# First hand-synchronised five-engine version of the layernorm, fake-quantised attention and top-2 expert FFN kernel

A Trainium2 kernel in raw Bass, reviewed for correctness before it was run.

## The reference

~~~python
import numpy as np
import jax
import jax.numpy as jnp
def _softmax(x, axis=-1):
    return jax.nn.softmax(x, axis=axis)
def _gelu(x):
    return jax.nn.gelu(x, approximate=True)
def _silu(x):
    return jax.nn.silu(x)
def _sigmoid(x):
    return jax.nn.sigmoid(x)
def _layernorm(x, axis=-1, eps=1e-05):
    m = jnp.mean(x, axis=axis, keepdims=True)
    v = jnp.var(x, axis=axis, keepdims=True)
    return (x - m) / jnp.sqrt(v + eps)
def _scatter_add(tgt, idx, src, axis=0):
    return tgt.at[idx].add(src)
def _segment_sum(src, seg, n):
    return jax.ops.segment_sum(src, seg, n)
kernel_name = 'mk_xattn_ffn_d1_seqx_r4_184825'
def setup_inputs(seed: int=0):
    np.random.seed(seed)
    _w = jnp.asarray
    def _rec_inputs():
        import jax
        import jax.numpy as jnp
        _rk = jax.random.key(seed)
        x = -0.000125 + 0.9999 * jax.random.normal(jax.random.fold_in(_rk, 1), (2, 512, 1024), jnp.float32)
        _lenS = 512 - jax.random.randint(jax.random.fold_in(_rk, 7), (2,), 0, max(1, 512 // 4) + 1, jnp.int32)
        _lenS2 = 1024 - jax.random.randint(jax.random.fold_in(_rk, 8), (2,), 0, max(1, 1024 // 4) + 1, jnp.int32)
        _ctx_4096P = jax.random.normal(jax.random.fold_in(_rk, 11), (2, 16, 1024), jnp.float32)
        _ctx_4096c = jax.random.dirichlet(jax.random.fold_in(_rk, 511), 0.3 * jnp.ones((16,), jnp.float32), (2, 1024))
        _ctx_4096t = jnp.einsum('bsk,bkd->bsd', _ctx_4096c, _ctx_4096P)
        _ctx_4096t = _ctx_4096t * jax.lax.rsqrt(jnp.mean(jnp.square(_ctx_4096t)) + 1e-12) * 0.953939
        ctx_4096 = -5.72187e-05 + 0.999849 * (_ctx_4096t + 0.3 * jax.random.normal(jax.random.fold_in(_rk, 611), (2, 1024, 1024), jnp.float32))
        return (x, ctx_4096)
    x, ctx_4096 = _rec_inputs()
    def _L0_xattn_setup():
        import jax, jax.numpy as jnp
        import numpy as np
        QMIN = 0.0
        QMAX = 255.0
        def fake_quant(x, scale, zp):
            s = scale.reshape(())
            z = zp.reshape(())
            q = jnp.clip(jnp.round(x / s + z), QMIN, QMAX)
            return (q - z) * s
        key = jax.random.key(seed)
        k1, k2 = jax.random.split(key)
        B, M, K, N = (4, 512, 1024, 1024)
        x1 = jax.random.normal(k1, (B, M, K), dtype=jnp.float32)
        x2 = jax.random.normal(k2, (B, K, N), dtype=jnp.float32)
        x1_scale = jnp.full((1,), 8.0 / 255.0, dtype=jnp.float32)
        x1_zp = jnp.full((1,), 128.0, dtype=jnp.float32)
        x2_scale = jnp.full((1,), 8.0 / 255.0, dtype=jnp.float32)
        x2_zp = jnp.full((1,), 128.0, dtype=jnp.float32)
        return {'x1': x1, 'x2': x2, 'x1_scale': x1_scale, 'x1_zp': x1_zp, 'x2_scale': x2_scale, 'x2_zp': x2_zp}
    _L0_xattn_all = _L0_xattn_setup()
    _L0_xattn_in = {k: v for k, v in _L0_xattn_all.items() if k in ('x1_scale', 'x1_zp', 'x2_scale', 'x2_zp')}
    del _L0_xattn_all
    def _L0_ffn_setup():
        import jax, jax.numpy as jnp
        import numpy as np
        B, S, D = (4, 512, 1024)
        NUM_EXPERTS, TOP_K = (3, 2)
        def _expert_outputs(h, w1, b1, w2, b2):
            pre = jnp.einsum('bsd,edf->ebsf', h, w1) + b1[:, None, None, :]
            act = jnp.stack([jnp.tanh(pre[0]), jax.nn.gelu(pre[1], approximate=False), jax.nn.silu(pre[2])])
            return jnp.einsum('ebsf,efd->ebsd', act, w2) + b2[:, None, None, :]
        key = jax.random.key(seed)
        ks = jax.random.split(key, 8)
        scale_in = 1.0 / np.sqrt(D)
        scale_gate = 1.0 / np.sqrt(D + 1)
        return {'h': jax.random.normal(ks[0], (B, S, D), dtype=jnp.float32), 'gate_w': jax.random.uniform(ks[1], (D + 1, NUM_EXPERTS), minval=-scale_gate, maxval=scale_gate, dtype=jnp.float32), 'gate_b': jnp.zeros((NUM_EXPERTS,), dtype=jnp.float32), 'w1': jax.random.uniform(ks[2], (NUM_EXPERTS, D, D), minval=-scale_in, maxval=scale_in, dtype=jnp.float32), 'b1': jnp.zeros((NUM_EXPERTS, D), dtype=jnp.float32), 'w2': jax.random.uniform(ks[3], (NUM_EXPERTS, D, D), minval=-scale_in, maxval=scale_in, dtype=jnp.float32), 'b2': jnp.zeros((NUM_EXPERTS, D), dtype=jnp.float32)}
    _L0_ffn_all = _L0_ffn_setup()
    _L0_ffn_in = {k: v for k, v in _L0_ffn_all.items() if k in ('gate_w', 'gate_b', 'w1', 'b1', 'w2', 'b2')}
    del _L0_ffn_all
    return {'x': x, 'ctx_4096': ctx_4096, 'L0_xattn_x1_scale': _L0_xattn_in['x1_scale'], 'L0_xattn_x1_zp': _L0_xattn_in['x1_zp'], 'L0_xattn_x2_scale': _L0_xattn_in['x2_scale'], 'L0_xattn_x2_zp': _L0_xattn_in['x2_zp'], 'L0_ffn_gate_w': _L0_ffn_in['gate_w'], 'L0_ffn_gate_b': _L0_ffn_in['gate_b'], 'L0_ffn_w1': _L0_ffn_in['w1'], 'L0_ffn_b1': _L0_ffn_in['b1'], 'L0_ffn_w2': _L0_ffn_in['w2'], 'L0_ffn_b2': _L0_ffn_in['b2']}
def reference(x, ctx_4096, L0_xattn_x1_scale, L0_xattn_x1_zp, L0_xattn_x2_scale, L0_xattn_x2_zp, L0_ffn_gate_w, L0_ffn_gate_b, L0_ffn_w1, L0_ffn_b1, L0_ffn_w2, L0_ffn_b2):
    import jax
    import jax.numpy as jnp
    def _L0_xattn_ref(x1, x2, x1_scale, x1_zp, x2_scale, x2_zp):
        import jax, jax.numpy as jnp
        import numpy as np
        QMIN = 0.0
        QMAX = 255.0
        def fake_quant(x, scale, zp):
            s = scale.reshape(())
            z = zp.reshape(())
            q = jnp.clip(jnp.round(x / s + z), QMIN, QMAX)
            return (q - z) * s
        q1 = fake_quant(x1, x1_scale, x1_zp)
        q2 = fake_quant(x2, x2_scale, x2_zp)
        return jnp.matmul(q1, q2)
    def _L0_ffn_ref(h, gate_w, gate_b, w1, b1, w2, b2):
        import jax, jax.numpy as jnp
        import numpy as np
        B, S, D = (4, 512, 1024)
        NUM_EXPERTS, TOP_K = (3, 2)
        def _expert_outputs(h, w1, b1, w2, b2):
            pre = jnp.einsum('bsd,edf->ebsf', h, w1) + b1[:, None, None, :]
            act = jnp.stack([jnp.tanh(pre[0]), jax.nn.gelu(pre[1], approximate=False), jax.nn.silu(pre[2])])
            return jnp.einsum('ebsf,efd->ebsd', act, w2) + b2[:, None, None, :]
        b, s, d = h.shape
        vision_len = int(s * 0.3)
        text_strength = jnp.mean(jnp.abs(h[:, vision_len:, :]), axis=(1, 2), keepdims=True)
        vision_strength = jnp.mean(jnp.abs(h[:, :vision_len, :]), axis=(1, 2), keepdims=True)
        modality_ratio = text_strength / (vision_strength + 1e-08)
        modality_ratio = jnp.broadcast_to(modality_ratio, (b, s, 1))
        router_input = jnp.concatenate([h, modality_ratio], axis=-1)
        gate_logits = router_input @ gate_w + gate_b
        gate_scores = jax.nn.softmax(gate_logits, axis=-1)
        top_val, top_idx = jax.lax.top_k(gate_scores, TOP_K)
        top_val = top_val / (jnp.sum(top_val, axis=-1, keepdims=True) + 1e-08)
        expert_out = _expert_outputs(h, w1, b1, w2, b2)
        moe_out = jnp.zeros_like(h)
        batch_idx = jnp.arange(b)
        for i in range(TOP_K):
            j = top_idx[:, 0, i]
            out_i = expert_out[j, batch_idx]
            moe_out = moe_out + top_val[..., i:i + 1] * out_i
        return moe_out
    x = x + _L0_xattn_ref(_layernorm(x, axis=-1), ctx_4096, L0_xattn_x1_scale, L0_xattn_x1_zp, L0_xattn_x2_scale, L0_xattn_x2_zp)
    x = x + _L0_ffn_ref(_layernorm(x, axis=-1), L0_ffn_gate_w, L0_ffn_gate_b, L0_ffn_w1, L0_ffn_b1, L0_ffn_w2, L0_ffn_b2)
    return x
_drawn_inputs = setup_inputs
def setup_inputs(seed=0):
    import zlib
    import numpy as np
    out = dict(_drawn_inputs(seed))
    spreads = {'L0_ffn_gate_b': (0.0, 0.8), 'L0_ffn_b1': (0.0, 0.8), 'L0_ffn_b2': (0.0, 2.0)}
    factors = {'L0_ffn_gate_w': 8.0, 'L0_ffn_w1': 8.0, 'L0_ffn_w2': 8.0}
    for name, (base, spread) in spreads.items():
        noise = np.random.default_rng([zlib.crc32(name.encode()), seed]).standard_normal(out[name].shape)
        drawn = base * np.exp(spread * noise) if base else spread * noise
        out[name] = jnp.asarray(drawn.astype(out[name].dtype))
    for name, factor in factors.items():
        out[name] = (out[name] * factor).astype(out[name].dtype)
    return out
~~~

## The kernel

A first version; none has passed the check yet.

The kernel fuses both layers into one program with explicit semaphores on all five engines. Attention runs on centred integer codes in bf16, with the zero-point terms restored as a row term and a column term. The FFN loads only the two experts chosen per batch, splits each fp32 operand into a rounded high part and a low remainder, and sums three fp32r products per tile. Weights stream through an eight-slot ring while the second batch's layernorm, routing and attention are fitted around the first batch's work.

~~~python
from contextlib import ExitStack
import concourse.bass as bass
from concourse import mybir
B, S, D = 2, 512, 1024
KC = 1024
P = 128
NE = 3
TOP_K = 2
VISION = int(S * 0.3)
LN_EPS = 1e-5
QC = 128.0
TT = S // P
KT = D // P
H = D // 2
PAIRS = B * TOP_K
UNITS = 4
CH = 4
RAW = 8
CTXN = B * KT
ALU = mybir.AluOpType
ACT = mybir.ActivationFunctionType
AX = mybir.AxisListType
F32 = mybir.dt.float32
F32R = mybir.dt.float32r
BF16 = mybir.dt.bfloat16
U8 = mybir.dt.uint8
I32 = mybir.dt.int32
EXPERT_ACT = [ACT.Tanh, ACT.Gelu, ACT.Silu]
def build(nc, x, ctx_in, s1, z1, s2, z2, gate_w, gate_b, w1, b1, w2, b2, out):
    x_v = x.rearrange("b (t p) d -> (b t) p d", p=P)
    out_v = out.rearrange("b (t p) d -> (b t) p d", p=P)
    ctx_v = ctx_in.rearrange("b (k p) n -> (b k) p n", p=P)
    w1_v = w1.rearrange("e (k p) n -> p (e k) n", p=P)
    w2_v = w2.rearrange("e (k p) n -> p (e k) n", p=P)
    b1_v = b1.rearrange("e (f p) -> (e f) p", p=P)
    with ExitStack() as st:
        at = [(nc.sbuf_base + 63) // 64 * 64]
        def sb(name, shape, dt, offset=None):
            size = {F32: 4, F32R: 4, I32: 4, BF16: 2, U8: 1}[dt]
            for n in shape[1:]:
                size *= n
            here = at[0] if offset is None else offset
            if offset is None:
                at[0] += (size + 31) // 32 * 32
            return nc.alloc_sbuf_tensor_at(name, shape, dt, offset=here)
        def sem(name):
            return st.enter_context(nc.semaphore(name))
        w_hi, w_lo = [], []
        w_slot = []
        for i in range(2):
            w_slot.append(at[0])
            w_hi.append(sb(f"w_hi{i}", [P, KT, H], F32R))
            w_lo.append(sb(f"w_lo{i}", [P, KT, H], F32R))
        raw = sb("raw", [P, RAW, D], F32)
        xres = sb("xres", [P, B * TT, D], F32)
        hT_hi = sb("hT_hi", [P, KT, S], F32R)
        hT_lo = sb("hT_lo", [P, KT, S], F32R)
        act_at = at[0]
        act_hi = sb("act_hi", [P, KT, S], F32R)
        act_lo = sb("act_lo", [P, KT, S], F32R)
        hbuf = sb("hbuf", [P, 2, D], F32)
        b2row = hbuf[:, 0, :]
        scratch = sb("scratch", [P, 2, H], F32)
        ctxq = [sb(f"ctxq{b}", [P, KT, D], BF16, act_at + b * KT * D * 2) for b in range(B)]
        o = w_slot[1]
        q1T = sb("q1T", [P, KT, S], BF16, o); o += KT * S * 2
        q1 = sb("q1", [P, TT, D], BF16, o); o += TT * D * 2
        q1u = sb("q1u", [P, 2, D], U8, o); o += 2 * D
        ctxu = sb("ctxu", [P, 4, D], U8, o); o += 4 * D
        ybuf = sb("ybuf", [P, 2, D], F32, o); o += 2 * D * 4
        ident = sb("ident", [P, P], F32)
        ident_b = sb("ident_b", [P, P], BF16)
        ones = sb("ones", [P, P], F32)
        ones_b = sb("ones_b", [P, P], BF16)
        vis_text = sb("vis_text", [P, 2, TT], F32)
        gw = sb("gw", [P, KT, 4], F32)
        gw_hi = sb("gw_hi", [P, KT, 4], F32R)
        gw_lo = sb("gw_lo", [P, KT, 4], F32R)
        gw_last = sb("gw_last", [P, NE], F32)
        gb = sb("gb", [P, NE], F32)
        b1n = sb("b1n", [NE * KT, P], F32)
        b1T = sb("b1T", [P, NE * KT], F32)
        qp = sb("qp", [P, 4], F32)
        qc = sb("qc", [P, 8], F32)
        inv1, inv2, s12, d1, d2, c1, cd, kd = (qc[:, i:i + 1] for i in range(8))
        bn = sb("bn", [P, TT, 2, 6], F32)
        mv = sb("mv", [P, TT, 2], F32)
        var = sb("var", [P, TT], F32)
        std = sb("std", [P, TT], F32)
        rt = sb("rt", [P, 3, TT], F32)
        rstd = sb("rstd", [P, TT], F32)
        rowsum = sb("rowsum", [P, B * TT], F32)
        rterm = sb("rterm", [P, B * TT], F32)
        absum = sb("absum", [P, B * TT], F32)
        vt = sb("vt", [P, 2, TT], F32)
        vts = sb("vts", [P, 2], F32)
        ratio = sb("ratio", [P, 3], F32)
        gbias = sb("gbias", [P, NE], F32)
        lg = sb("lg", [P, NE, TT], F32)
        ex = sb("ex", [P, NE, TT], F32)
        sc = sb("sc", [P, NE, TT], F32)
        sel = sb("sel", [P, 8, TT], F32)
        pick = sb("pick", [1, 8], F32)
        expert = sb("expert", [1, PAIRS], I32)
        gate = sb("gate", [P, PAIRS * TT], F32)
        ps = st.enter_context(nc.psum_tensor("ps", [P, 8, 512], F32))
        x_in = [sem(f"x_in{t}") for t in range(TT)]
        raw_in = [sem(f"raw_in{i}") for i in range(RAW)]
        small_in = sem("small_in")
        b2_in = sem("b2_in")
        raw_done = sem("raw_done")
        const_ready = sem("const_ready")
        qc_ready = sem("qc_ready")
        gw_ready = sem("gw_ready")
        dve_step = sem("dve_step")
        act_step = sem("act_step")
        var_ready = sem("var_ready")
        std_ready = sem("std_ready")
        q1u_ready = sem("q1u_ready")
        q1_ready = sem("q1_ready")
        q1T_ps = sem("q1T_ps")
        q1T_ready = sem("q1T_ready")
        ctxq_ready = sem("ctxq_ready")
        attn_done = sem("attn_done")
        rterm_ready = sem("rterm_ready")
        col_ready = sem("col_ready")
        xcol_ready = sem("xcol_ready")
        y_ready = sem("y_ready")
        x1_ready = sem("x1_ready")
        h_ready = sem("h_ready")
        hT_ps = sem("hT_ps")
        hT_hi_ready = sem("hT_hi_ready")
        hT_lo_ready = sem("hT_lo_ready")
        abs_ready = sem("abs_ready")
        vt_ready = sem("vt_ready")
        ratio_ps = sem("ratio_ps")
        logit_ps = sem("logit_ps")
        exp_in = sem("exp_in")
        exp_ready = sem("exp_ready")
        sel_ready = sem("sel_ready")
        b1T_ps = sem("b1T_ps")
        b1T_ready = sem("b1T_ready")
        w_hi_ready = sem("w_hi_ready")
        g1_done = sem("g1_done")
        act_ready = sem("act_ready")
        act_lo_ready = sem("act_lo_ready")
        g2_done = sem("g2_done")
        y2_done = sem("y2_done")
        b2_used = sem("b2_used")
        out_done = sem("out_done")
        SMALL = 8
        def raw_chunk(n):
            return raw[:, n, :].rearrange("p (k n) -> p k n", k=2)
        block = st.enter_context(nc.Block())
        @block.sync
        def _(sp):
            for b in range(B):
                for t in range(TT):
                    sp.dma_start(xres[:, b * TT + t, :], x_v[b * TT + t]).then_inc(x_in[t], 16)
            for c in range(CTXN):
                if c >= RAW:
                    sp.wait_ge(raw_done, c - RAW + 1)
                sp.dma_start(raw[:, c % RAW, :], ctx_v[c]).then_inc(raw_in[c % RAW], 16)
            with sp.Fori(0, PAIRS) as p:
                sp.wait_ge(sel_ready, p + 1)
                e = sp.value_load(expert[0:1, bass.ds(p, 1)], min_val=0, max_val=NE - 1)
                for j in range(UNITS):
                    w_v = w1_v if j < 2 else w2_v
                    for g in range(CH):
                        n = CH * j + g
                        sp.wait_ge(raw_done, p * (UNITS * CH) + (CTXN + n - RAW + 1))
                        sp.dma_start(raw_chunk(n % RAW),
                                     w_v[:, bass.ds(e * KT + 2 * g, 2), (j % 2) * H:(j % 2 + 1) * H],
                                     ).then_inc(raw_in[n % RAW], 16)
                    if j == 0:
                        sp.wait_ge(b2_used, p * TT)
                        sp.dma_start(b2row, b2[bass.ds(e, 1), :].to_broadcast([P, D])).then_inc(b2_in, 16)
        @block.gpsimd
        def _(pool):
            nc.gpsimd.memset(ones[:], 1.0).then_inc(const_ready, 1)
            nc.gpsimd.memset(ones_b[:], 1.0).then_inc(const_ready, 1)
            nc.gpsimd.memset(gw[:], 0.0).then_inc(const_ready, 1)
            pool.wait_ge(const_ready, 3)
            nc.gpsimd.affine_select(out=ident[:], in_=ones[:], compare_op=ALU.is_equal, fill=0.0, base=0,
                                    pattern=[[-1, P]], channel_multiplier=1).then_inc(const_ready, 1)
            nc.gpsimd.affine_select(out=ident_b[:], in_=ones_b[:], compare_op=ALU.is_equal, fill=0.0, base=0,
                                    pattern=[[-1, P]], channel_multiplier=1).then_inc(const_ready, 1)
            nc.gpsimd.affine_select(out=vis_text[:, 0, :], in_=ones[:, 0:TT], compare_op=ALU.is_ge, fill=0.0,
                                    base=VISION - 1, pattern=[[-P, TT]], channel_multiplier=-1
                                    ).then_inc(const_ready, 1)
            nc.gpsimd.affine_select(out=vis_text[:, 1, :], in_=ones[:, 0:TT], compare_op=ALU.is_ge, fill=0.0,
                                    base=-VISION, pattern=[[P, TT]], channel_multiplier=1
                                    ).then_inc(const_ready, 1)
            for b in range(B):
                for k in range(KT):
                    c = b * KT + k
                    pool.wait_ge(raw_done, c + 1)
                    nc.gpsimd.tensor_scalar(ctxq[b][:, k, :], ctxu[:, c % 4, :], -QC, 1.0, ALU.add, ALU.mult
                                            ).then_inc(ctxq_ready, 1)
                for t in range(TT):
                    if t == 0:
                        pool.wait_ge(col_ready, 2 * b + 2)
                    pool.wait_ge(q1u_ready, b * TT + t + 1)
                    xt = xres[:, b * TT + t, :]
                    nc.gpsimd.tensor_tensor(xt, xt, scratch[:].rearrange("p a n -> p (a n)"), ALU.add
                                            ).then_inc(xcol_ready, 1)
            for b in range(B):
                for m in range(2 * TT):
                    pool.wait_ge(y2_done, (TOP_K * b + TOP_K - 1) * 2 * TT + m + 1)
                    t, c = b * TT + m % TT, (m // TT) * H
                    pool.dma_start(out_v[t, :, c:c + H], xres[:, t, c:c + H]).then_inc(out_done, 16)
            pool.wait_ge(out_done, 16 * B * 2 * TT)
        @block.scalar
        def _(act):
            with nc.allow_non_contiguous_dma(reason="small operands"):
                act.dma_start(qp[:, 0:1], s1.to_broadcast([P, 1])).then_inc(small_in, 16)
                act.dma_start(qp[:, 1:2], z1.to_broadcast([P, 1])).then_inc(small_in, 16)
                act.dma_start(qp[:, 2:3], s2.to_broadcast([P, 1])).then_inc(small_in, 16)
                act.dma_start(qp[:, 3:4], z2.to_broadcast([P, 1])).then_inc(small_in, 16)
                act.wait_ge(const_ready, 3)
                act.dma_start(gw[:, :, 0:NE], gate_w[0:D, :].rearrange("(k p) e -> p k e", p=P)
                              ).then_inc(small_in, 16)
                act.dma_start(gw_last[:], gate_w[D:D + 1, :].to_broadcast([P, NE])).then_inc(small_in, 16)
                act.dma_start(gb[:], gate_b.rearrange("(a e) -> a e", a=1).to_broadcast([P, NE])
                              ).then_inc(small_in, 16)
                act.dma_start(b1n[:], b1_v).then_inc(small_in, 16)
            def sqrt_var(i):
                act.wait_ge(var_ready, i)
                nc.scalar.activation(std[:], var[:], ACT.Sqrt).then_inc(std_ready, 1)
            def quant_ctx(c):
                act.wait_ge(raw_in[c % RAW], 16 * (c // RAW + 1))
                if c >= 4:
                    act.wait_ge(ctxq_ready, c - 3)
                nc.scalar.activation(ctxu[:, c % 4, :], raw[:, c % RAW, :], ACT.Identity,
                                     bias=qp[:, 3:4], scale=inv2).then_inc(raw_done, 1)
            def centre_q1(b, t):
                act.wait_ge(q1u_ready, b * TT + t + 1)
                if b:
                    act.wait_ge(q1T_ps, t + 1)
                nc.scalar.activation(q1[:, t, :], q1u[:, t % 2, :], ACT.Copy, bias=-QC,
                                     accum_out=rowsum[:, b * TT + t:b * TT + t + 1]).then_inc(q1_ready, 1)
            def load_q1T(b, t):
                act.wait_ge(q1T_ps, b * TT + t + 1)
                nc.scalar.activation(q1T[:, :, t * P:(t + 1) * P],
                                     ps[:, 6 + t % 2, :].bitcast(BF16).rearrange("p (k s) -> p k s", k=KT),
                                     ACT.Copy).then_inc(q1T_ready, 1)
            def col_term(b):
                act.wait_ge(attn_done, 5 * b + 3)
                if b:
                    act.wait_ge(xcol_ready, b * TT)
                    act.wait_ge(abs_ready, b * TT)
                    act.wait_ge(act_step, b * TT)
                for c in range(2):
                    nc.scalar.activation(scratch[:, c, :], ps[:, 4 + c, :], ACT.Copy, scale=c1
                                         ).then_inc(col_ready, 1)
            def attn_out(b, t):
                if t == 0:
                    act.wait_ge(rterm_ready, b + 1)
                act.wait_ge(attn_done, 5 * b + (t + 1 if t < 2 else t + 2))
                i = b * TT + t
                if i >= 2:
                    act.wait_ge(x1_ready, i - 1)
                for c in range(2):
                    nc.scalar.activation(ybuf[:, t % 2, c * H:(c + 1) * H], ps[:, 2 * (t % 2) + c, :],
                                         ACT.Identity, bias=rterm[:, i:i + 1], scale=s12).then_inc(y_ready, 1)
            def split_h(b, t):
                i = b * TT + t
                act.wait_ge(h_ready, i + 1)
                if i:
                    act.wait_ge(act_step, i)
                nc.scalar.activation(scratch[:].rearrange("p a n -> p (a n)"), hbuf[:, t % 2, :], ACT.Abs,
                                     accum_out=absum[:, i:i + 1]).then_inc(abs_ready, 1)
                act.wait_ge(hT_ps, i + 1)
                for c in range(2):
                    nc.scalar.activation(hT_hi[:, 4 * c:4 * c + 4, t * P:(t + 1) * P],
                                         ps[:, 4 + 2 * (t % 2) + c, :].rearrange("p (k s) -> p k s", k=4),
                                         ACT.Copy).then_inc(hT_hi_ready, 1)
            def gate_exp(b):
                act.wait_ge(exp_in, b + 1)
                nc.scalar.activation(ex[:], lg[:], ACT.Exp).then_inc(exp_ready, 1)
            act.wait_ge(qc_ready, 1)
            sqrt_var(1)
            quant_ctx(0)
            for t in range(TT):
                centre_q1(0, t)
                quant_ctx(t + 1)
                load_q1T(0, t)
            for k in range(TT + 1, KT):
                quant_ctx(k)
            sqrt_var(2)
            for t in range(TT):
                centre_q1(1, t)
            col_term(0)
            for t in range(TT):
                attn_out(0, t)
            for t in range(TT):
                load_q1T(1, t)
            sqrt_var(3)
            for t in range(TT):
                split_h(0, t)
                quant_ctx(KT + 2 * t)
                quant_ctx(KT + 2 * t + 1)
            gate_exp(0)
            def w_hi_chunk(n_of_p, p, n):
                u, g = n // CH, n % CH
                act.wait_ge(raw_in[n % RAW], p * (16 * UNITS * CH // RAW) + 16 * (CTXN // RAW + n // RAW + 1))
                if g == 0 and n_of_p is not None:
                    act.wait_ge(*n_of_p)
                nc.scalar.activation(w_hi[u % 2][:, 2 * g:2 * g + 2, :], raw_chunk(n % RAW), ACT.Copy
                                     ).then_inc(w_hi_ready, 1)
            for g in range(CH):
                w_hi_chunk(None, 0, g)
            col_term(1)
            for t in range(TT):
                attn_out(1, t)
            with act.Fori(0, B) as b:
                for s in range(TOP_K):
                    p = b * TOP_K + s
                    e = act.value_load(expert[0:1, bass.ds(p, 1)], min_val=0, max_val=NE - 1)
                    for ee in range(NE):
                        with act.If(e == ee):
                            for f in range(KT):
                                j, g = f // TT, f % TT
                                if j == 0:
                                    if s == 0:
                                        free = (g2_done, p * KT) if g == 0 else None
                                    else:
                                        free = (g2_done, p * KT)
                                else:
                                    free = (g1_done, p * KT + TT)
                                w_hi_chunk(free, p, CH * (j + 1) + g)
                                act.wait_ge(g1_done, p * KT + f + 1)
                                if f >= 2:
                                    act.wait_ge(act_lo_ready, p * KT + f - 1)
                                bias = b1T[:, ee * KT + f:ee * KT + f + 1]
                                nc.scalar.activation(scratch[:, f % 2, :], ps[:, f % 2, :], EXPERT_ACT[ee],
                                                     bias=bias)
                                nc.scalar.activation(act_hi[:, f, :], ps[:, f % 2, :], EXPERT_ACT[ee],
                                                     bias=bias).then_inc(act_ready, 1)
                    for g in range(CH):
                        w_hi_chunk((g1_done, p * KT + 2 * TT), p, CH * 3 + g)
                        if s == 1:
                            pass
                    if s == 0:
                        for g in range(CH):
                            w_hi_chunk((g2_done, p * KT + TT), p, CH * 4 + g)
                    else:
                        with act.If(b == 0):
                            sqrt_var(4)
                            for t in range(TT):
                                split_h(1, t)
                            gate_exp(1)
                            for g in range(CH):
                                w_hi_chunk((g2_done, 2 * KT - TT), 1, CH * 4 + g)
        @block.vector
        def _(dve):
            steps = [0]
            def then(ins):
                steps[0] += 1
                ins.then_inc(dve_step, 1)
                dve.wait_ge(dve_step, steps[0])
            V = nc.vector
            def tile_stats(b, t, src):
                for c in range(2):
                    last = V.bn_stats(bn[:, t, c, :], src[:, c * H:(c + 1) * H])
                then(last)
                then(V.bn_aggr(mv[:, t, :], bn[:, t].rearrange("p a s -> p (a s)")))
            def var_out():
                V.tensor_scalar(var[:], mv[:, :, 1], LN_EPS, None, ALU.add).then_inc(var_ready, 1)
            def rsqrt(i):
                dve.wait_ge(std_ready, i)
                then(V.reciprocal(rt[:, 0, :], std[:]))
                then(V.tensor_tensor(rt[:, 1, :], rt[:, 0, :], var[:], ALU.mult))
                then(V.tensor_tensor(rt[:, 2, :], rt[:, 1, :], rt[:, 0, :], ALU.mult))
                then(V.tensor_scalar(rt[:, 1, :], rt[:, 2, :], -0.5, 1.5, ALU.mult, ALU.add))
                then(V.tensor_tensor(rstd[:], rt[:, 1, :], rt[:, 0, :], ALU.mult))
            def norm(b, t, src):
                return V.tensor_scalar(hbuf[:, t % 2, :], src, mv[:, t, 0:1], rstd[:, t:t + 1],
                                       ALU.subtract, ALU.mult)
            def x_stats(b):
                for t in range(TT):
                    dve.wait_ge(x_in[t], 16 * (b + 1))
                    tile_stats(b, t, xres[:, b * TT + t, :])
                if b:
                    dve.wait_ge(std_ready, b)
                var_out()
            def q1_codes(b, t):
                i = b * TT + t
                then(norm(b, t, xres[:, i, :]))
                if i >= 2:
                    dve.wait_ge(q1_ready, i - 1)
                V.tensor_scalar(q1u[:, t % 2, :], hbuf[:, t % 2, :], inv1, qp[:, 1:2], ALU.mult, ALU.add
                                ).then_inc(q1u_ready, 1)
            def row_term(b):
                a = b * TT
                dve.wait_ge(q1_ready, a + TT)
                then(V.tensor_scalar(rterm[:, a:a + TT], rowsum[:, a:a + TT], d2, cd, ALU.mult, ALU.add))
                V.tensor_scalar(rterm[:, a:a + TT], rterm[:, a:a + TT], s12, None, ALU.mult
                                ).then_inc(rterm_ready, 1)
            def attn_add(b, t):
                i = b * TT + t
                dve.wait_ge(y_ready, 2 * i + 2)
                dve.wait_ge(xcol_ready, i + 1)
                V.tensor_tensor(xres[:, i, :], ybuf[:, t % 2, :], xres[:, i, :], ALU.add).then_inc(x1_ready, 1)
                dve.wait_ge(x1_ready, i + 1)
                tile_stats(b, t, xres[:, i, :])
            def h_tile(b, t):
                i = b * TT + t
                if t >= 2:
                    dve.wait_ge(hT_ps, i - 1)
                    dve.wait_ge(abs_ready, i - 1)
                norm(b, t, xres[:, i, :]).then_inc(h_ready, 1)
            def h_lo(b, t):
                i = b * TT + t
                for c in range(2):
                    dve.wait_ge(hT_hi_ready, 2 * i + c + 1)
                    V.tensor_tensor(hT_lo[:, 4 * c:4 * c + 4, t * P:(t + 1) * P],
                                    ps[:, 4 + 2 * (t % 2) + c, :].rearrange("p (k s) -> p k s", k=4),
                                    hT_hi[:, 4 * c:4 * c + 4, t * P:(t + 1) * P].bitcast(F32),
                                    ALU.subtract).then_inc(hT_lo_ready, 1)
            def choose(b):
                dve.wait_ge(abs_ready, (b + 1) * TT)
                ab = absum[:, b * TT:(b + 1) * TT]
                V.tensor_tensor(vt[:, 0, :], vis_text[:, 0, :], ab, ALU.mult).then_inc(vt_ready, 1)
                V.tensor_tensor(vt[:, 1, :], vis_text[:, 1, :], ab, ALU.mult).then_inc(vt_ready, 1)
                dve.wait_ge(ratio_ps, b + 1)
                then(V.tensor_reduce(vts[:], ps[:, 1, 0:2 * TT].rearrange("p (a t) -> p a t", a=2), AX.X, ALU.add))
                then(V.tensor_scalar(ratio[:, 0:1], vts[:, 0:1], 1.0 / (VISION * D), 1e-8, ALU.mult, ALU.add))
                then(V.reciprocal(ratio[:, 1:2], ratio[:, 0:1]))
                then(V.tensor_scalar(ratio[:, 2:3], vts[:, 1:2], 1.0 / ((S - VISION) * D), ratio[:, 1:2],
                                     ALU.mult, ALU.mult))
                then(V.scalar_tensor_tensor(out=gbias[:], in0=gw_last[:], scalar=ratio[:, 2:3], in1=gb[:],
                                            op0=ALU.mult, op1=ALU.add))
                dve.wait_ge(logit_ps, b + 1)
                lps = ps[:, 0, 0:4 * TT].rearrange("p (t e) -> p e t", e=4)
                for e in range(NE):
                    last = V.tensor_scalar(sc[:, e, :], lps[:, e, :], gbias[:, e:e + 1], None, ALU.add)
                then(last)
                top, low, mid, a, c = (sel[:, i, :] for i in range(5))
                then(V.tensor_tensor(a, sc[:, 0, :], sc[:, 1, :], ALU.max))
                then(V.tensor_tensor(top, a, sc[:, 2, :], ALU.max))
                for e in range(NE):
                    last = V.tensor_tensor(lg[:, e, :], sc[:, e, :], top, ALU.subtract)
                last.then_inc(exp_in, 1)
                dve.wait_ge(exp_ready, b + 1)
                then(V.tensor_tensor(a, ex[:, 0, :], ex[:, 1, :], ALU.add))
                then(V.tensor_tensor(c, a, ex[:, 2, :], ALU.add))
                then(V.reciprocal(a, c))
                for e in range(NE):
                    last = V.tensor_tensor(sc[:, e, :], ex[:, e, :], a, ALU.mult)
                then(last)
                V.tensor_tensor(a, sc[:, 0, :], sc[:, 1, :], ALU.max)
                then(V.tensor_tensor(c, sc[:, 0, :], sc[:, 1, :], ALU.min))
                V.tensor_tensor(top, a, sc[:, 2, :], ALU.max)
                V.tensor_tensor(low, c, sc[:, 2, :], ALU.min)
                then(V.tensor_tensor(a, a, sc[:, 2, :], ALU.min))
                then(V.tensor_tensor(mid, a, c, ALU.max))
                one = lambda i: pick[0:1, i:i + 1]
                s0 = lambda e: sc[0:1, e, 0:1]
                V.tensor_tensor(one(0), s0(0), top[0:1, 0:1], ALU.is_ge)
                V.tensor_tensor(one(1), s0(1), top[0:1, 0:1], ALU.is_ge)
                V.tensor_tensor(one(2), s0(1), low[0:1, 0:1], ALU.is_le)
                then(V.tensor_tensor(one(3), s0(2), low[0:1, 0:1], ALU.is_le))
                V.tensor_scalar(one(0), one(0), -1.0, 1.0, ALU.mult, ALU.add)
                V.tensor_scalar(one(1), one(1), -1.0, 2.0, ALU.mult, ALU.add)
                then(V.tensor_scalar(one(4), one(2), -1.0, 2.0, ALU.mult, ALU.add))
                then(V.tensor_tensor(one(5), one(0), one(1), ALU.mult))
                then(V.scalar_tensor_tensor(out=one(6), in0=one(4), scalar=one(3), in1=one(2),
                                            op0=ALU.mult, op1=ALU.add))
                then(V.tensor_tensor(one(7), one(5), one(6), ALU.add))
                V.tensor_copy(expert[0:1, 2 * b:2 * b + 1], one(5)).then_inc(sel_ready, 1)
                V.tensor_scalar(expert[0:1, 2 * b + 1:2 * b + 2], one(7), -1.0, 3.0, ALU.mult, ALU.add
                                ).then_inc(sel_ready, 1)
                then(V.tensor_tensor(a, top, mid, ALU.add))
                then(V.tensor_scalar(c, a, 1e-8, None, ALU.add))
                then(V.reciprocal(a, c))
                V.tensor_tensor(gate[:, 8 * b:8 * b + 4], top, a, ALU.mult)
                then(V.tensor_tensor(gate[:, 8 * b + 4:8 * b + 8], mid, a, ALU.mult))
            def w_lo_chunk(p, n):
                u, g = n // CH, n % CH
                dve.wait_ge(w_hi_ready, p * (UNITS * CH) + n + 1)
                V.tensor_tensor(w_lo[u % 2][:, 2 * g:2 * g + 2, :], raw_chunk(n % RAW),
                                w_hi[u % 2][:, 2 * g:2 * g + 2, :].bitcast(F32), ALU.subtract
                                ).then_inc(raw_done, 1)
            dve.wait_ge(small_in, 16 * SMALL)
            V.reciprocal(inv1, qp[:, 0:1])
            V.reciprocal(inv2, qp[:, 2:3])
            V.tensor_tensor(s12, qp[:, 0:1], qp[:, 2:3], ALU.mult)
            V.tensor_scalar(d1, qp[:, 1:2], -1.0, QC, ALU.mult, ALU.add)
            then(V.tensor_scalar(d2, qp[:, 3:4], -1.0, QC, ALU.mult, ALU.add))
            V.tensor_tensor(c1, s12, d1, ALU.mult)
            then(V.tensor_scalar(kd, d1, float(KC), None, ALU.mult))
            V.tensor_tensor(cd, kd, d2, ALU.mult).then_inc(qc_ready, 1)
            then(V.tensor_copy(gw_hi[:], gw[:]))
            V.tensor_tensor(gw_lo[:], gw[:], gw_hi[:].bitcast(F32), ALU.subtract).then_inc(gw_ready, 1)
            dve.wait_ge(b1T_ps, 1)
            V.tensor_copy(b1T[:], ps[:, 0, 0:NE * KT]).then_inc(b1T_ready, 1)
            for b in range(B):
                x_stats(b)
                rsqrt(b + 1)
                for t in range(TT):
                    q1_codes(b, t)
            row_term(0)
            row_term(1)
            for t in range(TT):
                attn_add(0, t)
            var_out()
            rsqrt(3)
            h_tile(0, 0)
            for t in range(TT):
                if t + 1 < TT:
                    h_tile(0, t + 1)
                h_lo(0, t)
            choose(0)
            for g in range(CH):
                w_lo_chunk(0, g)
            for t in range(TT):
                attn_add(1, t)
            var_out()
            with dve.Fori(0, B) as b:
                for s in range(TOP_K):
                    p = b * TOP_K + s
                    dve.wait_ge(b2_in, p * 16 + 16)
                    for f in range(KT):
                        w_lo_chunk(p, CH * (f // TT + 1) + f % TT)
                        if f < TT:
                            if f == 0:
                                dve.wait_ge(y2_done, p * KT)
                            xt = xres[:, bass.ds(b * TT + f, 1), :].rearrange("p a n -> p (a n)")
                            V.scalar_tensor_tensor(out=xt, in0=b2row, scalar=gate[:, bass.ds(p * TT + f, 1)],
                                                   in1=xt, op0=ALU.mult, op1=ALU.add).then_inc(b2_used, 1)
                        dve.wait_ge(act_ready, p * KT + f + 1)
                        V.tensor_tensor(act_lo[:, f, :], scratch[:, f % 2, :], act_hi[:, f, :].bitcast(F32),
                                        ALU.subtract).then_inc(act_lo_ready, 1)
                    dve.wait_ge(b2_used, p * TT + TT)
                    def result(m):
                        dve.wait_ge(g2_done, p * KT + m + 1)
                        c = (m // TT) * H
                        xt = xres[:, bass.ds(b * TT + m % TT, 1), c:c + H].rearrange("p a n -> p (a n)")
                        V.scalar_tensor_tensor(out=xt, in0=ps[:, 2 + m % 2, :],
                                               scalar=gate[:, bass.ds(p * TT + m % TT, 1)],
                                               in1=xt, op0=ALU.mult, op1=ALU.add).then_inc(y2_done, 1)
                    for g in range(CH):
                        w_lo_chunk(p, CH * 3 + g)
                    if s == 0:
                        for m in range(TT):
                            result(m)
                        for g in range(CH):
                            w_lo_chunk(p, CH * 4 + g)
                            result(TT + g)
                    else:
                        with dve.If(b == 0):
                            rsqrt(4)
                            h_tile(1, 0)
                        for m in range(TT):
                            with dve.If(b == 0):
                                if m + 1 < TT:
                                    h_tile(1, m + 1)
                                h_lo(1, m)
                            result(m)
                        with dve.If(b == 0):
                            choose(1)
                        for g in range(CH):
                            with dve.If(b == 0):
                                w_lo_chunk(1, CH * 4 + g)
                            result(TT + g)
        @block.tensor
        def _(pe):
            T = nc.tensor
            def transpose_q1(b, t):
                i = b * TT + t
                pe.wait_ge(q1_ready, i + 1)
                if i >= 2:
                    pe.wait_ge(q1T_ready, i - 1)
                bank = ps[:, 6 + t % 2, :].bitcast(BF16)
                for k in range(KT):
                    last = T.transpose(bank[:, k * P:(k + 1) * P], q1[:, t, k * P:(k + 1) * P], ident_b[:])
                last.then_inc(q1T_ps, 1)
            def attention(b):
                pe.wait_ge(q1T_ready, b * TT + TT)
                for k in range(KT):
                    pe.wait_ge(ctxq_ready, b * KT + k + 1)
                    for t in range(2):
                        for c in range(2):
                            last = T.matmul(ps[:, 2 * t + c, :], q1T[:, k, t * P:(t + 1) * P],
                                            ctxq[b][:, k, c * H:(c + 1) * H], start=k == 0, stop=k == KT - 1)
                        if k == KT - 1:
                            last.then_inc(attn_done, 1)
                    for c in range(2):
                        last = T.matmul(ps[:, 4 + c, :], ones_b[:], ctxq[b][:, k, c * H:(c + 1) * H],
                                        start=k == 0, stop=k == KT - 1)
                last.then_inc(attn_done, 1)
                for t in range(2, TT):
                    pe.wait_ge(y_ready, 2 * (b * TT + t - 1))
                    for k in range(KT):
                        for c in range(2):
                            last = T.matmul(ps[:, 2 * (t % 2) + c, :], q1T[:, k, t * P:(t + 1) * P],
                                            ctxq[b][:, k, c * H:(c + 1) * H], start=k == 0, stop=k == KT - 1)
                    last.then_inc(attn_done, 1)
            def transpose_h(b, t):
                i = b * TT + t
                pe.wait_ge(h_ready, i + 1)
                if t >= 2:
                    pe.wait_ge(hT_lo_ready, 2 * (i - 1))
                for k in range(KT):
                    last = T.transpose(ps[:, 4 + 2 * (t % 2) + k // 4, (k % 4) * P:(k % 4 + 1) * P],
                                       hbuf[:, t % 2, k * P:(k + 1) * P], ident[:])
                last.then_inc(hT_ps, 1)
            def gate_products(b):
                pe.wait_ge(vt_ready, 2 * b + 2)
                T.matmul(ps[:, 1, 0:2 * TT], ones[:], vt[:].rearrange("p a t -> p (a t)"), start=True, stop=True
                         ).then_inc(ratio_ps, 1)
                for t in range(TT):
                    pe.wait_ge(hT_lo_ready, 2 * (b * TT + t) + 2)
                    n = 0
                    for k in range(KT):
                        tok = slice(t * P, (t + 1) * P)
                        for h, g in ((hT_hi, gw_hi), (hT_hi, gw_lo), (hT_lo, gw_hi)):
                            last = T.matmul(ps[:, 0, 4 * t:4 * t + 4], h[:, k, tok], g[:, k, :],
                                            start=n == 0, stop=n == 3 * KT - 1)
                            n += 1
                last.then_inc(logit_ps, 1)
            pe.wait_ge(const_ready, 7)
            pe.wait_ge(small_in, 16 * SMALL)
            T.transpose(ps[:, 0, 0:NE * KT], b1n[:], ident[0:NE * KT, 0:NE * KT]).then_inc(b1T_ps, 1)
            pe.wait_ge(b1T_ready, 1)
            for t in range(TT):
                transpose_q1(0, t)
            attention(0)
            for t in range(TT):
                transpose_q1(1, t)
            pe.wait_ge(col_ready, 2)
            pe.wait_ge(q1T_ready, 2 * TT)
            for t in range(TT):
                transpose_h(0, t)
            pe.wait_ge(y_ready, 2 * TT)
            pe.wait_ge(gw_ready, 1)
            gate_products(0)
            pe.wait_ge(hT_lo_ready, 2 * TT)
            pe.wait_ge(exp_in, 1)
            attention(1)
            pe.wait_ge(y_ready, 4 * TT)
            with pe.Fori(0, B) as b:
                for s in range(TOP_K):
                    p = b * TOP_K + s
                    for f in range(KT):
                        j, g = f // TT, f % TT
                        if f >= 2:
                            pe.wait_ge(act_ready, p * KT + f - 1)
                        n = 0
                        fs = slice(g * P, (g + 1) * P)
                        for k in range(KT):
                            if g == 0 and k % 2 == 0:
                                pe.wait_ge(raw_done, p * (UNITS * CH) + (CTXN + CH * j + k // 2 + 1))
                            for w, h in ((w_hi, hT_hi), (w_hi, hT_lo), (w_lo, hT_hi)):
                                last = T.matmul(ps[:, f % 2, :], w[j][:, k, fs], h[:, k, :],
                                                start=n == 0, stop=n == 3 * KT - 1)
                                n += 1
                        last.then_inc(g1_done, 1)
                    for m in range(2 * TT):
                        j, t = m // TT, m % TT
                        if m >= 2:
                            pe.wait_ge(y2_done, p * KT + m - 1)
                        n = 0
                        tok = slice(t * P, (t + 1) * P)
                        for k in range(KT):
                            if t == 0 and k % 2 == 0:
                                pe.wait_ge(raw_done, p * (UNITS * CH) + (CTXN + CH * (2 + j) + k // 2 + 1))
                            if m == 0:
                                pe.wait_ge(act_lo_ready, p * KT + k + 1)
                            for a, w in ((act_hi, w_hi), (act_hi, w_lo), (act_lo, w_hi)):
                                last = T.matmul(ps[:, 2 + m % 2, :], a[:, k, tok], w[j][:, k, :],
                                                start=n == 0, stop=n == 3 * KT - 1)
                                n += 1
                        last.then_inc(g2_done, 1)
                        if s == 1 and m < TT:
                            with pe.If(b == 0):
                                transpose_h(1, m)
                        if s == 1 and m == TT:
                            with pe.If(b == 0):
                                gate_products(1)
_INS = ["x", "ctx_4096", "L0_xattn_x1_scale", "L0_xattn_x1_zp", "L0_xattn_x2_scale", "L0_xattn_x2_zp",
        "L0_ffn_gate_w", "L0_ffn_gate_b", "L0_ffn_w1", "L0_ffn_b1", "L0_ffn_w2", "L0_ffn_b2"]
def kernel(**inputs):
    import numpy as np
    import concourse.bacc as bacc
    from concourse.bass_utils import run_bass_kernel_spmd
    nc = bacc.Bacc("TRN2", target_bir_lowering=False, num_devices=1)
    arrays, args = {}, []
    for name in _INS:
        a = np.ascontiguousarray(inputs[name])
        arrays[f"in_{name}_dram"] = a
        args.append(nc.dram_tensor(f"in_{name}_dram", a.shape, mybir.dt.from_np(a.dtype), kind="ExternalInput").ap())
    out = nc.dram_tensor("out_0_dram", (B, S, D), F32, kind="ExternalOutput").ap()
    build(nc, *args, out)
    r = run_bass_kernel_spmd(nc, [arrays], core_ids=[0])
    return r.results[0]["out_0_dram"]
~~~

## The check

The check is the build for the chip, then a run in the instruction-level simulator with its race detector on. The run must end, and the outputs must be finite and agree with the reference within bounds. The ways it can end:

A. it passes
B. a data race: two accesses to the same memory (SBUF, PSUM or DRAM) that nothing orders, a PSUM bank conflict among them
C. a semaphore race: a wait that different increments can meet, or an increment or clear that is not ordered with a wait and can change what the wait sees
D. deadlock or hang: instructions wait on each other for ever, whether the build finds the cycle, the simulator stops, or the run times out
E. NaN or inf turns up in an output or on the way
F. wrong values: finite, but they differ from the reference by more than the check allows
G. a read of memory that was never written or still holds another tile's data, or an access out of bounds
H. the build refuses the kernel: no space, an operand or instruction that the hardware rules do not allow, or a check of the builder such as low-precision accumulation
I. the chip stops the program with an error

## The review, before the run

**Space.** The listed tiles sum to 212,640 bytes per partition, against about 208 KiB usable. The overlays fit: two `ctxq` tiles fill `act_hi` and `act_lo`, and 30 KiB of q1, ctx and y buffers lie in the 32 KiB `w_slot[1]`. PSUM is exactly eight banks.

**Attention, batch 0.**
- PE increments `attn_done` at t=0, t=1, the ones product, t=2 and t=3, giving 1 to 5. `attn_out` waits for 1, 2, 4 and 5, and `col_term(0)` for 3.
- Banks 0–3 are rewritten only after `pe.wait_ge(y_ready, 2 * (b * TT + t - 1))`, which covers both halves of the bank pair.
- Banks 6 and 7 are reused under `q1T_ready, i - 1`.
- `q1u` has two slots guarded by `q1_ready, i - 1`. `ctxu` has four guarded by `ctxq_ready, c - 3`.
- Pool adds the column term to `xres` only after `col_ready` and `q1u_ready`, so DVE has finished reading that tile.
- `scratch` passes from Pool's add to the first `Abs` through `xcol_ready`, then `x1_ready` and the `h_ready` chain.

**DVE chains.** `then()` increments `dve_step` and waits for it, so dependent small operations are fenced. `var`, `std` and `mv` are reused only after their readers.

**Weight ring.** `raw_in[n % RAW]` is reissued only after `raw_done` shows its slot consumed. The 16 ACT increments of `raw_done` precede DVE's through `w_hi_ready`. The per-pair formulas agree, with n=16..19 of pair p equal to n=0..3 of pair p+1.

**x loads.** `x_in` has one semaphore per t, and the batch 0 and batch 1 loads are issued back to back on it. The test `dve.wait_ge(x_in[t], 16 * (b + 1))` with b=0 asks for 16 while two transfers may each be adding. The Trainium skill's page "DMA: Bandwidth & Descriptors" says such a wait can pass on a mixture of both transfers' engine completions. This is a real weakness on the chip. Whether the detector reports it depends on whether it treats transfers of one queue as ordered.

**ACT's own step counter.** This deserves the least trust. `act_step` is created with the other semaphores and waited on twice. In `split_h` the wait is `if i: act.wait_ge(act_step, i)`, and in `col_term` it is `act.wait_ge(act_step, b * TT)`. Every `then_inc` in the file was checked against it. The `Abs` activation increments `abs_ready`, the copies increment `hT_hi_ready`, and `then()` increments `dve_step`. No instruction on any engine increments `act_step`, so it stays at 0.

Following ACT: `sqrt_var(3)` and `split_h(0, 0)` run, because i=0 skips the wait. `quant_ctx(8)` and `quant_ctx(9)` then run. `split_h(0, 1)` waits for `act_step >= 1` and never returns.

- `abs_ready` stays at 1 and `hT_hi_ready` at 2.
- DVE finishes `h_lo(0, 0)`, then stops in `h_tile(0, 2)` on `dve.wait_ge(abs_ready, i - 1)`, which needs 1 and passes. It halts in `h_lo(0, 1)`, which needs `hT_hi_ready` 3.
- PE stops in `transpose_h(0, 3)` for lack of `h_ready` 4.
- Pool waits for `raw_done` 11. SP waits for `sel_ready`.

No timing or data value avoids this.

**Other checks.** The fp32r operands are written as F32R by their producers and the gate width is padded to 4. DVE operations read at most one PSUM tensor. The codes −128..127 are exact in bf16. Multiplying by a reciprocal instead of dividing can move a rare code by one.

**What could come sooner.** The build could refuse an operand form, such as `s1.to_broadcast([P, 1])` on a one-dimensional input, or the detector could object to the shared `x_in`. No unordered data access was found before the stop apart from the one `x_in` implies.

Chances: A 0.01, B 0.06, C 0.26, D 0.55, E 0.01, F 0.02, G 0.02, H 0.06, I 0.01.

Forecast: D

## The result

The version failed with a semaphore race.

~~~text
SemaphoreRace: DVE (I-1137) waits for semaphore $100 x_in0 >= 16, which can be met by SP (I-105) (incremented it to 16) and also by SP (I-109) (incremented it to 32): on hardware the wait may pass after either.
~~~

## The repair

A later version passed the same check. Against the failing version:

~~~diff
--- before.py
+++ after.py
@@ -104,7 +104,7 @@
         expert = sb("expert", [1, PAIRS], I32)
         gate = sb("gate", [P, PAIRS * TT], F32)
         ps = st.enter_context(nc.psum_tensor("ps", [P, 8, 512], F32))
-        x_in = [sem(f"x_in{t}") for t in range(TT)]
+        x_in = [sem(f"x_in{i}") for i in range(B * TT)]
         raw_in = [sem(f"raw_in{i}") for i in range(RAW)]
         small_in = sem("small_in")
         b2_in = sem("b2_in")
@@ -113,7 +113,6 @@
         qc_ready = sem("qc_ready")
         gw_ready = sem("gw_ready")
         dve_step = sem("dve_step")
-        act_step = sem("act_step")
         var_ready = sem("var_ready")
         std_ready = sem("std_ready")
         q1u_ready = sem("q1u_ready")
@@ -156,7 +155,7 @@
         def _(sp):
             for b in range(B):
                 for t in range(TT):
-                    sp.dma_start(xres[:, b * TT + t, :], x_v[b * TT + t]).then_inc(x_in[t], 16)
+                    sp.dma_start(xres[:, b * TT + t, :], x_v[b * TT + t]).then_inc(x_in[b * TT + t], 16)
             for c in range(CTXN):
                 if c >= RAW:
                     sp.wait_ge(raw_done, c - RAW + 1)
@@ -249,7 +248,6 @@
                 if b:
                     act.wait_ge(xcol_ready, b * TT)
                     act.wait_ge(abs_ready, b * TT)
-                    act.wait_ge(act_step, b * TT)
                 for c in range(2):
                     nc.scalar.activation(scratch[:, c, :], ps[:, 4 + c, :], ACT.Copy, scale=c1
                                          ).then_inc(col_ready, 1)
@@ -267,7 +265,7 @@
                 i = b * TT + t
                 act.wait_ge(h_ready, i + 1)
                 if i:
-                    act.wait_ge(act_step, i)
+                    act.wait_ge(abs_ready, i)
                 nc.scalar.activation(scratch[:].rearrange("p a n -> p (a n)"), hbuf[:, t % 2, :], ACT.Abs,
                                      accum_out=absum[:, i:i + 1]).then_inc(abs_ready, 1)
                 act.wait_ge(hT_ps, i + 1)
@@ -313,6 +311,7 @@
             col_term(1)
             for t in range(TT):
                 attn_out(1, t)
+            act.wait_ge(xcol_ready, B * TT)
             with act.Fori(0, B) as b:
                 for s in range(TOP_K):
                     p = b * TOP_K + s
@@ -339,8 +338,6 @@
                                                      bias=bias).then_inc(act_ready, 1)
                     for g in range(CH):
                         w_hi_chunk((g1_done, p * KT + 2 * TT), p, CH * 3 + g)
-                        if s == 1:
-                            pass
                     if s == 0:
                         for g in range(CH):
                             w_hi_chunk((g2_done, p * KT + TT), p, CH * 4 + g)
@@ -379,7 +376,7 @@
                                        ALU.subtract, ALU.mult)
             def x_stats(b):
                 for t in range(TT):
-                    dve.wait_ge(x_in[t], 16 * (b + 1))
+                    dve.wait_ge(x_in[b * TT + t], 16)
                     tile_stats(b, t, xres[:, b * TT + t, :])
                 if b:
                     dve.wait_ge(std_ready, b)
~~~

## Which parts matter

Each of these was run through the same check:

- the repair without its part at lines 116 to 116 (from `act_step = sem("act_step")`) of the failing version: passed the check
- only the part of the repair at lines 159 to 252 (from `sp.dma_start(xres[:, b * TT + t, :], x_v[b * TT + t]).then_inc(x_in[t]`) of the failing version: was refused by the build ("IndexError: list index out of range /   line 694, in kernel: build(nc, *args, out) /   line 155, in build: @block.sync")
- only the part of the repair at lines 342 to 382 (from `if s == 1:`) of the failing version: was refused by the build ("IndexError: list index out of range /   line 693, in kernel: build(nc, *args, out) /   line 353, in build: @block.vector")
- the repair without its part at lines 107 to 107 (from `x_in = [sem(f"x_in{t}") for t in range(TT)]`) of the failing version: was refused by the build ("IndexError: list index out of range /   line 692, in kernel: build(nc, *args, out) /   line 154, in build: @block.sync")
- the repair without its part at lines 316 to 316 (from `with act.Fori(0, B) as b:`) of the failing version: failed with a data race ("RaceCondition: Single-core race (core 0) / WRITE(scratch_60) without proper synchronization with prior op READ(scratch_60) which is Pool instruction #36, but this WRITE is only synchronized with Pool instructions through #34. / Prior Instruction I-331 :  PL TensorTensor wait:S[q1u_ready]>=8 out=[dt.float32@xres_54_set+7168:[[8192, 128], [1, 1024]]] in=[dt.float32@xres_54_set+7168:[[8192, 128], [1, 1024]], dt.float32@scratch_60_set:[[1024, 128], [1, 1024]]] op=AluOpType.add  update:S[xcol_ready]++1")
- the repair without its part at lines 342 to 382 (from `if s == 1:`) of the failing version: deadlocked ("DeadlockException: Deadlock detected! / simulate(): machine quiescent with 44 timeline(s) still parked — deadlock: /   core 0 I-1187: parked on SemWait { wait: SyncWait { sync_type: semaphore, id: 100, ant_name: Some("x_in0"), wait_mode: sem_ge_imm, wait_value: Some(32), wait_reg: None }, receive_overhead_ns: 7 }")

## Why

**The fault.** SP issues all eight x loads with nothing between them: `sp.dma_start(xres[:, b * TT + t, :], x_v[b * TT + t]).then_inc(x_in[t], 16)`. The list is `x_in = [sem(f"x_in{t}") for t in range(TT)]`, four semaphores for eight transfers. Each semaphore is therefore raised by the batch 0 load of tile t and, four transfers later, by the batch 1 load. DVE separates the two only by value: `dve.wait_ge(x_in[t], 16 * (b + 1))`.

**The message.** In the first trip of `x_stats`, b=0 and t=0, DVE asks for `x_in0 >= 16`. SP does not wait for DVE before issuing the second load, so that load may already be adding when DVE waits. The tool names SP I-105, which brings the semaphore to 16, and I-109, which brings it to 32. Their distance of four fits one trip of the outer loop, which issues four loads. Nothing makes the first 16 counts come from the first transfer alone. The batch 1 wait for 32 is not in doubt, because 32 is the whole total of both transfers.

**What removes it.** Three lines form one change: the list grows to `B * TT`, SP uses `x_in[b * TT + t]`, and DVE waits `dve.wait_ge(x_in[b * TT + t], 16)`. Each semaphore then belongs to one transfer, and 16 is its full count. That is a cure, since the value can come from only one place. The part runs show that the lines depend on each other:
- With the old list, the build fails with `IndexError: list index out of range`. The same happens when the SP part or the DVE part is applied alone.
- With the list and SP changed but the DVE line old, the run deadlocks. SP raises `x_in0` once, by 16, in its first trip. DVE reaches the b=1, t=0 wait later and asks for 32. No instruction adds the rest.

**Two other faults, repaired as well.**

`act_step` is waited on in `split_h` and `col_term`, and no `then_inc` names it. Its value stays 0, so `split_h(0, 1)` could never pass. The repair puts `act.wait_ge(abs_ready, i)` in `split_h`. In `col_term` it drops the wait, because `act.wait_ge(abs_ready, b * TT)` already stands there. Leaving the unused declaration in place still passed.

`act.wait_ge(xcol_ready, B * TT)` before the ACT loop is also needed: without it the run fails with a data race on `scratch`.
- The read named is Pool's add with `q1u_ready>=8`, which is b=1, t=3, the eighth add.
- ACT's last `attn_out` has i=7 and waits for `x1_ready` 6. The sixth DVE `attn_add` waits for `xcol_ready` 6.
- ACT therefore knows of six adds, which matches "only synchronized with Pool instructions through #34" against #36.
- The tool text does not print the writer. By the code, ACT's next writes to `scratch` are the expert activations.

Removing `if s == 1:` and `pass` changes nothing.

**Not settled.** No run keeps the `act_step` waits with `x_in` repaired, so that deadlock rests on the code alone (not run).

## On a chip

It can do harm. The Trainium skill's page "DMA: Bandwidth & Descriptors" says that when two transfers in flight share one semaphore, a wait for the first one's count can pass on early completions of the second, and it reports stale partitions seen on trn2. Here `tile_stats` could then read rows of `xres` that had not landed; no chip run of this kernel is shown.

## The review in hindsight

The review named the cause and chose another letter. It quoted the `x_in` wait, gave the right mechanism and called it "a real weakness on the chip".

The step that went wrong was "Whether the detector reports it depends on whether it treats transfers of one queue as ordered." That gave too little weight to the evidence at hand. The page it cited says completion is not first-in first-out per issuing engine, and the check counts a wait that different increments can meet as a failure in itself.

Code order then decides which fault comes first. The `x_in` wait opens the first `x_stats` trip. The `act_step` wait in `split_h(0, 1)` comes only after batch 0's attention and layernorm.

The `act_step` reasoning was sound: the name has no increment. One sentence there contradicts itself, saying that DVE "stops" in `h_tile(0, 2)` on a wait that "passes".

The `scratch` line followed the buffer only as far as the first `Abs`. Following it on to the expert activations would have shown that ACT had seen six of Pool's eight adds. The review limited its claim to accesses before the stop, so that claim was not false.

## What to carry to other kernels

Unless the wait takes the whole total of the transfers, give each DMA that can be in flight its own semaphore, or make the issuer wait for the earlier transfer or its consumer before reusing one: a threshold such as `16 * (b + 1)` does not tell two unordered transfers apart. When semaphores are split, change the list, the increment and the wait together, since a wait left at the old total waits for ever. When several faults are found, put them in execution order before deciding which one shows first. Follow a shared scratch buffer to its last reuse, and count how many of its readers the next writer has really waited for.
